# A change to a kernel

A Trainium2 kernel in Tile. Each change is traced through the code before it is run; then its result is given, and at the end why.

## The inputs

From the reference program:

~~~python
kernel_name = 'mk_conv_seq_d2_conv_nchw64_a5f704'
~~~

The reference program's inputs, by name, type and shape:

~~~text
x: float32 [8, 64, 64, 64]
L0_conv_wq: float32 [64, 64]
L0_conv_bq: float32 [64]
L0_conv_wk: float32 [64, 64]
L0_conv_bk: float32 [64]
L0_conv_wv: float32 [64, 64]
L0_conv_bv: float32 [64]
L1_conv_move1: float32 [1, 64, 1, 1]
L1_conv_w1: float32 [64, 64, 1, 1]
L1_conv_cb1: float32 [64]
L1_conv_gamma1: float32 [64]
L1_conv_beta1: float32 [64]
L1_conv_rm1: float32 [64]
L1_conv_rv1: float32 [64]
L1_conv_move3: float32 [1, 64, 1, 1]
L1_conv_w3: float32 [64, 64, 3, 3]
L1_conv_cb3: float32 [64]
L1_conv_gamma3: float32 [64]
L1_conv_beta3: float32 [64]
L1_conv_rm3: float32 [64]
L1_conv_rv3: float32 [64]
L1_conv_move5: float32 [1, 64, 1, 1]
L1_conv_w5: float32 [64, 64, 5, 5]
L1_conv_cb5: float32 [64]
L1_conv_gamma5: float32 [64]
L1_conv_beta5: float32 [64]
L1_conv_rm5: float32 [64]
L1_conv_rv5: float32 [64]
L1_conv_gw: float32 [64, 16]
L1_conv_gb: float32 [64]
~~~

## The kernel

This version passes the check below.

~~~python
from contextlib import ExitStack
import concourse.bass as bass
import concourse.tile as tile
from concourse import mybir
from concourse._compat import with_exitstack
from concourse.masks import make_identity
F32 = mybir.dt.float32
BF16 = mybir.dt.bfloat16
I32 = mybir.dt.int32
AF = mybir.ActivationFunctionType
ALU = mybir.AluOpType
AX = mybir.AxisListType
PSUM = bass.MemoryType.PSUM
P = 128
C = 64
HH = 64
N = HH * HH
KS = (1, 3, 5)
QB = 512
NQ = N // QB
NK = N // P
ROWS = QB // HH
H = C
BN_EPS = 1e-5
TAPS = [[(r, c) for r in range(k) for c in range(k)] for k in KS]
FIRST = [0, 1, 10, 35]
LOW, HIGH = 1e-20, 1e20
@with_exitstack
def conv_seq_kernel(ctx, tc, x, wq, wk, wv, vecs, w1, w3, w5, wtap, gw, out):
    nc = tc.nc
    n_pairs = x.shape[0] * x.shape[1] // P
    xf = x.rearrange("b c h w -> (b c) (h w)")
    of = out.rearrange("b c h w -> (b c) (h w)")
    img = [slice(0, C), slice(C, P)]
    cp = ctx.enter_context(tc.tile_pool(name="const", bufs=1))
    xp = ctx.enter_context(tc.tile_pool(name="xp", bufs=2))
    bp = ctx.enter_context(tc.tile_pool(name="blocks", bufs=10))
    ep = ctx.enter_context(tc.tile_pool(name="ep", bufs=4))
    fp = ctx.enter_context(tc.tile_pool(name="fp", bufs=1))
    sm = ctx.enter_context(tc.tile_pool(name="small", bufs=2))
    ps_s = ctx.enter_context(tc.tile_pool(name="ps_s", bufs=2, space=PSUM))
    ps_a = ctx.enter_context(tc.tile_pool(name="ps_a", bufs=1, space=PSUM))
    ps_m = ctx.enter_context(tc.tile_pool(name="ps_m", bufs=2, space=PSUM))
    def m_tile(name):
        return ps_m.tile([P, QB], F32, tag="m", name=name)
    def load_x(name, rows):
        xt = xp.tile([P, N], F32, tag="x", name=f"x_{name}")
        for c in range(4):
            nc.sync.dma_start(out=xt[:, bass.ts(c, N // 4)], in_=xf[rows, bass.ts(c, N // 4)])
        return xt
    wq_s = cp.tile([P, P], F32, tag="wq", name="wq_s")
    wk_s = cp.tile([P, P], F32, tag="wk", name="wk_s")
    wv_s = cp.tile([P, P], F32, tag="wv", name="wv_s")
    gw_s = cp.tile([P, P], F32, tag="gw", name="gw_s")
    vec = cp.tile([P, 21], F32, tag="vec", name="vec")
    for t, src in ((wq_s, wq), (wk_s, wk), (vec, vecs), (wv_s, wv)):
        nc.scalar.dma_start(out=t, in_=src)
    w_all = xp.tile([P, 35 * C], F32, tag="x", name="w_all")
    w_tap = xp.tile([P, FIRST[3], C], F32, tag="v", name="w_tap")
    xt = load_x("0", slice(0, P))
    taps = [slice(0, C), slice(C, 10 * C), slice(10 * C, 35 * C)]
    for n in (2, 1, 0):
        for h in range(2):
            nc.sync.dma_start(
                out=w_all[img[h], taps[n]], in_=(w1, w3, w5)[n].rearrange("o i a b -> o (i a b)")
            )
    for h in range(2):
        nc.sync.dma_start(out=w_tap[img[h]], in_=wtap)
    nc.sync.dma_start(out=gw_s, in_=gw)
    move, cb, gamma = vec[:, 0:3], vec[:, 3:6], vec[:, 6:9]
    beta, rm, rv = vec[:, 9:12], vec[:, 12:15], vec[:, 15:18]
    bq_s, bv_s, gb_s = vec[:, 18:19], vec[:, 19:20], vec[:, 20:21]
    ones = cp.tile([P, P], F32, tag="ones", name="ones")
    nc.vector.memset(ones, 1.0)
    ident = cp.tile([P, P], F32, tag="ident", name="ident")
    make_identity(nc, ident)
    wu = cp.tile([P, P], F32, tag="wu", name="wu")
    nc.gpsimd.memset(wu, 0.0)
    fit = cp.tile([P, 2, n_pairs * (NQ + 1)], F32, tag="fit", name="fit")
    lim = cp.tile([P, 2], F32, tag="lim", name="lim")
    nc.vector.memset(lim[:, 0:1], -LOW)
    nc.vector.memset(lim[:, 1:2], HIGH)
    wt = cp.tile([P, FIRST[3], C], BF16, tag="wt", name="wt")
    pads = [k // 2 for k in KS]
    sy = [[]] + [
        [cp.tile([P, HH + k - 1, HH + k - 1], BF16, tag=f"s{k}{o}", name=f"s{k}{o}") for o in range(2)]
        for k in KS[1:]
    ]
    for t, pad in [(t, pad) for ts, pad in zip(sy, pads) for t in ts]:
        nc.gpsimd.memset(t[:, 0:pad, :], 0.0)
        nc.gpsimd.memset(t[:, HH + pad :, :], 0.0)
        nc.gpsimd.memset(t[:, pad : HH + pad, 0:pad], 0.0)
        nc.gpsimd.memset(t[:, pad : HH + pad, HH + pad :], 0.0)
    mm = cp.tile([P, P], F32, tag="mm", name="mm")
    kb = cp.tile([P, 1], F32, tag="kb", name="kb")
    bv2 = cp.tile([P, 1], F32, tag="bv2", name="bv2")
    ngb = cp.tile([P, 1], F32, tag="ngb", name="ngb")
    inv = cp.tile([P, 3], F32, tag="inv", name="inv")
    def projections():
        t = m_tile("mm_p")
        nc.tensor.matmul(t[:, 0:P], wq_s, wk_s, start=True, stop=True)
        nc.tensor.matmul(t[:, P : P + 1], wk_s, bq_s, start=True, stop=True)
        nc.vector.tensor_copy(mm, t[:, 0:P])
        nc.vector.tensor_copy(kb, t[:, P : P + 1])
        nc.vector.tensor_scalar(bv2, bv_s, 2.0, None, ALU.mult)
        nc.vector.tensor_scalar(ngb, gb_s, -1.0, None, ALU.mult)
        nc.vector.tensor_scalar(inv, rv, BN_EPS, None, ALU.add)
        nc.scalar.activation(inv, inv, AF.Sqrt)
    sf = cp.tile([P, 3], F32, tag="sf", name="sf")
    nm = cp.tile([P, 3], F32, tag="nm", name="nm")
    def weight_mean(n):
        one = slice(n, n + 1)
        nc.vector.tensor_reduce(nm[:, one], w_all[:, taps[n]], AX.X, ALU.add, negate=True)
        nc.vector.tensor_scalar(nm[:, one], nm[:, one], 1.0 / (C * KS[n] ** 2), None, ALU.mult)
    def weight_scale(n):
        one = slice(n, n + 1)
        nc.vector.tensor_reduce(
            sf[:, one], w_all[:, taps[n]], AX.X, ALU.add, apply_absolute_value=True
        )
        nc.vector.tensor_scalar(sf[:, one], sf[:, one], 1.0 / (C * KS[n] ** 2), None, ALU.mult)
    scale = cp.tile([P, 3], F32, tag="scale", name="scale")
    sh3 = cp.tile([P, 3], F32, tag="sh3", name="sh3")
    shift = cp.tile([P, 1], F32, tag="shift", name="shift")
    def norms():
        nc.vector.reciprocal(inv, inv)
        nc.vector.tensor_tensor(inv, inv, gamma, ALU.mult)
        nc.vector.tensor_tensor(scale, inv, sf, ALU.mult)
        nc.vector.tensor_tensor(sh3, cb, rm, ALU.subtract)
        nc.vector.tensor_tensor(sh3, sh3, inv, ALU.mult)
        nc.vector.tensor_tensor(sh3, sh3, beta, ALU.add)
        nc.vector.tensor_reduce(shift, sh3, AX.X, ALU.add)
    diag = cp.tile([C, 3, C], F32, tag="diag", name="diag")
    nmb = cp.tile([P, 3, C], F32, tag="nmb", name="nmb")
    def mean_rows():
        for n in range(3):
            nc.vector.tensor_scalar(diag[:, n, :], ident[0:C, 0:C], nm[0:C, n : n + 1], None, ALU.mult)
    def mean_rows_out():
        pm = m_tile("nmb_p")
        nc.tensor.matmul(
            pm[:, 0 : 3 * C], ones[0:C, :], diag.rearrange("p n c -> p (n c)"), start=True, stop=True
        )
        nc.vector.tensor_copy(nmb, pm[:, 0 : 3 * C].rearrange("p (n c) -> p n c", c=C))
    def centre(n):
        ws = w_tap[:, FIRST[n] : FIRST[n + 1], :]
        nc.vector.tensor_tensor(
            ws, ws, nmb[:, n : n + 1, :].broadcast_to([P, len(TAPS[n]), C]), ALU.add
        )
    def weight_signs(n):
        nc.scalar.activation(
            wt[:, FIRST[n] : FIRST[n + 1], :], w_tap[:, FIRST[n] : FIRST[n + 1], :], AF.Sign
        )
    class Pair:
        def __init__(self, name, xt):
            self.name, self.x = name, xt
            self.xs = sm.tile([P, 4], F32, tag="xs", name=f"xs_{name}")
            self.q, self.x2, self.s, self.y1, self.z, self.acc = {}, {}, {}, {}, {}, {}
            self.es, self.r = {}, {}
        def tile(self, pool, tag, i, shape=(P, QB), dtype=F32):
            return pool.tile(list(shape), dtype, tag=tag, name=f"{tag}_{self.name}_{i}")
        def mean_part(self, c):
            nc.vector.tensor_reduce(self.xs[:, c : c + 1], self.x[:, bass.ts(c, N // 4)], AX.X, ALU.add)
        def mean_scores(self):
            self.pm = m_tile(f"pm_{self.name}")
            for c in range(4):
                nc.tensor.matmul(
                    self.pm[:, 0:1], mm, self.xs[:, c : c + 1], start=(c == 0), stop=(c == 3)
                )
        def mean_scores_out(self):
            self.mx = self.tile(sm, "mx", 0, (P, 1))
            nc.vector.tensor_scalar(self.mx, self.pm[:, 0:1], 1.0 / N, None, ALU.mult)
            self.nmx = self.tile(sm, "nmx", 0, (P, 1))
            nc.vector.tensor_scalar(self.nmx, self.pm[:, 0:1], -1.0 / N, None, ALU.mult)
        def value_weights(self):
            self.v = self.tile(xp, "v", 0, (P, NK, P))
            wx = self.wx = self.tile(sm, "wx", 0, (P, C + 1))
            for b in range(2):
                nc.vector.tensor_copy(wx[img[b], 0:C], wv_s[img[b], img[b]])
            nc.vector.tensor_tensor(wx[:, C : C + 1], self.mx, kb, ALU.add)
        def values(self, g, unary=True):
            pv = ps_s.tile([P, 2, QB], F32, tag="s", name=f"pv_{self.name}_{g}")
            w = C + 1
            for i in range(4):
                for h in range(2):
                    for b in range(2):
                        nc.tensor.matmul(
                            pv[img[h], b, i * w : (i + 1) * w],
                            self.x[img[b], bass.ds((4 * g + i) * P + h * H, H)],
                            self.wx[img[b], :],
                            start=True,
                            stop=True,
                        )
            pvv = pv[:, :, 0 : 4 * w].rearrange("p b (t c) -> p b t c", c=w)
            nc.scalar.copy(
                self.v[:, 4 * g : 4 * g + 4, :].rearrange("p t (b c) -> p b t c", b=2),
                pvv[:, :, :, 0:C],
            )
            if unary:
                if g == 0:
                    self.eu = self.tile(sm, "eu", 0, (P, 2, NK))
                nc.scalar.activation(
                    self.eu[:, :, 4 * g : 4 * g + 4], pvv[:, :, :, C], AF.Exp
                )
        def unary_part(self, g):
            t = self.tile(sm, "cl", g)
            tv = t.rearrange("p (t b c) -> p b t c", b=2, c=C)
            nc.vector.tensor_tensor(
                tv,
                self.v[:, 4 * g : 4 * g + 4, :].rearrange("p t (b c) -> p b t c", b=2),
                self.eu[:, :, 4 * g : 4 * g + 4].unsqueeze(3).broadcast_to([P, 2, 4, C]),
                ALU.mult,
            )
            if g == 0:
                self.vu = t
            else:
                if g == 1:
                    old, self.vu = self.vu, self.tile(fp, "vu", 0)
                else:
                    old = self.vu
                nc.vector.tensor_tensor(self.vu, old, t, ALU.add)
        def unary_sum(self):
            su = self.tile(sm, "su2", 0, (P, 2))
            nc.vector.tensor_reduce(su, self.eu, AX.X, ALU.add)
            self.eub = self.tile(sm, "cl", "s")[:, 0:P]
            for b in range(2):
                nc.vector.tensor_scalar(self.eub[:, img[b]], ones[:, 0:C], su[:, b : b + 1], None, ALU.mult)
        def unary_end(self):
            po = self.po = m_tile(f"po_{self.name}")
            for t in range(4):
                nc.tensor.matmul(
                    po[:, 0:1], self.vu[:, bass.ts(t, P)], ones[:, 0:1], start=(t == 0), stop=(t == 3)
                )
            nc.tensor.matmul(po[:, 1:2], self.eub, ones[:, 0:1], start=True, stop=True)
        def unary_out(self):
            su = self.tile(sm, "su", 0, (P, 1))
            nc.vector.reciprocal(su, self.po[:, 1:2])
            self.check(su, n_pairs * NQ + int(self.name))
            self.ou = self.tile(sm, "ou", 0, (P, 1))
            nc.vector.scalar_tensor_tensor(self.ou, self.po[:, 0:1], su, bv2, ALU.mult, ALU.add)
        def shifted_unary(self):
            u = self.tile(sm, "u", 0, (P, 1))
            nc.vector.tensor_tensor(u, self.mx, kb, ALU.add)
            for b in range(2):
                nc.vector.tensor_scalar(wu[img[b], img[b]], ones[img[b], 0:C], u[img[b]], None, ALU.mult)
            us = self.tile(sm, "us", 0, (P, NQ))
            ux = self.tile(sm, "ux", 0, (P, NQ))
            um = self.tile(sm, "um", 0, (P, NQ))
            def logits(nb, again):
                pu = m_tile(f"pu_{self.name}_{nb}_{again}")
                nc.tensor.matmul(pu, wu, self.x[:, bass.ts(nb, QB)], start=True, stop=True)
                return pu
            for nb in range(NQ):
                nc.vector.tensor_reduce(um[:, nb : nb + 1], logits(nb, 0), AX.X, ALU.max)
            top = self.tile(sm, "top", 0, (P, 1))
            nc.vector.tensor_reduce(top, um, AX.X, ALU.max, negate=True)
            for nb in range(NQ):
                one = slice(nb, nb + 1)
                eu = self.tile(sm, "cl", f"e{nb}")
                nc.scalar.activation(eu, logits(nb, 1), AF.Exp, bias=top, accum_out=us[:, one])
                nc.vector.scalar_tensor_tensor(
                    eu, eu, 1.0, self.x[:, bass.ts(nb, QB)], ALU.mult, ALU.mult, accum_out=ux[:, one]
                )
            su = self.tile(sm, "su", 1, (P, 1))
            xu = self.tile(sm, "xu", 0, (P, 1))
            nc.vector.tensor_reduce(su, us, AX.X, ALU.add)
            nc.vector.tensor_reduce(xu, ux, AX.X, ALU.add)
            nc.vector.reciprocal(su, su)
            nc.vector.tensor_tensor(xu, xu, su, ALU.mult)
            po = m_tile(f"pw_{self.name}")
            nc.tensor.matmul(po[:, 0:1], wv_s, xu, start=True, stop=True)
            self.ou = self.tile(sm, "ou", 0, (P, 1))
            nc.vector.tensor_tensor(self.ou, po[:, 0:1], bv2, ALU.add)
        def check(self, r, i, sides=(0, 1)):
            w = r.shape[-1]
            for side in sides:
                junk = self.tile(sm, "ck", f"{i}_{side}", dtype=BF16)
                nc.scalar.activation(
                    junk[:, 0:w],
                    r,
                    AF.Sign,
                    bias=lim[:, side : side + 1],
                    scale=1.0 - 2.0 * side,
                    accum_out=fit[:, side, i : i + 1],
                )
        def query_tiles(self, qb):
            self.pq = [m_tile(f"pq{b}_{self.name}_{qb}") for b in range(2)]
        def queries(self, qb, b):
            nc.tensor.matmul(
                self.pq[b][img[b], :],
                mm[img[b], img[b]],
                self.x[img[b], bass.ts(qb, QB)],
                start=True,
                stop=True,
            )
        def queries_out(self, qb):
            q = self.q[qb] = self.tile(sm, "q", qb)
            nc.vector.tensor_scalar(q[img[0]], self.pq[0][img[0]], self.mx[img[0]], None, ALU.subtract)
            nc.scalar.activation(q[img[1]], self.pq[1][img[1]], AF.Identity, bias=self.nmx[img[1]])
        def scores(self, qb, j, neg=None):
            ps = ps_s.tile([P, 2, QB], F32, tag="s", name=f"ps_{self.name}_{qb}_{j}")
            for h in range(2):
                for b in range(2):
                    nc.tensor.matmul(
                        ps[img[h], b, :],
                        self.x[img[b], bass.ds(j * P + h * H, H)],
                        self.q[qb][img[b], :],
                        start=True,
                        stop=neg is None,
                    )
            if neg is not None:
                for b in range(2):
                    nc.tensor.matmul(ps[:, b, :], ones[img[b], :], neg[img[b], :], start=False, stop=True)
            e = ep.tile([P, 2, QB], F32, tag="e", name=f"e_{self.name}_{qb}_{j}")
            nc.scalar.activation(e, ps, AF.Exp, scale=1.0 / 8.0)
            return e
        def weighted(self, qb, j, e):
            if j == 0:
                self.acc[qb] = ps_a.tile([P, 2, QB], F32, tag="acc", name=f"acc_{self.name}_{qb}")
            for b in range(2):
                for h in range(2):
                    nc.tensor.matmul(
                        self.acc[qb][img[b], h, :],
                        self.v[img[h], j, img[b]],
                        e[img[h], b, :],
                        start=(j == 0),
                        stop=(j == NK - 1),
                    )
        def summed(self, qb, j, e):
            if j == 0:
                self.first = e
            elif j == 1:
                self.es[qb] = self.tile(sm, "es", qb, (P, 2, QB))
                nc.vector.tensor_tensor(self.es[qb], self.first, e, ALU.add)
            else:
                nc.vector.tensor_tensor(self.es[qb], self.es[qb], e, ALU.add)
        def weighted_out(self, qb):
            acc = self.acc[qb]
            self.acc[qb] = self.tile(fp, "o", qb, (P, 2, QB))
            nc.scalar.copy(self.acc[qb], acc)
        def sums(self, qb):
            self.sums_p = m_tile(f"su_{self.name}_{qb}")
            es = self.es.pop(qb)
            for b in range(2):
                for h in range(2):
                    i = 2 * b + h
                    nc.tensor.matmul(
                        self.sums_p[32 * i : 32 * i + 32, 0 : QB // 2],
                        ones[:, 0:32],
                        es[:, b, bass.ts(h, QB // 2)],
                        start=True,
                        stop=True,
                        tile_position=(0, 32 * i),
                    )
        def reciprocals(self, qb, part):
            if part == 0:
                self.rc = self.tile(fp, "rc", qb, (P, QB // 2))
            c = bass.ts(part, P)
            nc.vector.reciprocal(self.rc[:, c], self.sums_p[:, c])
        def spread(self, qb):
            self.r[qb] = self.tile(fp, "r", qb)
            for b in range(2):
                for s in range(2):
                    for h in range(2):
                        i, o = C * b + 32 * h, C * b + 32 * s
                        nc.sync.dma_start(
                            out=self.r[qb][o : o + 32, bass.ts(h, QB // 2)], in_=self.rc[i : i + 32, :]
                        )
        def sums_wide(self, qb):
            self.sums_p = m_tile(f"su_{self.name}_{qb}")
            es = self.es.pop(qb)
            for b in range(2):
                nc.tensor.matmul(self.sums_p[img[b], :], ones[:, 0:C], es[:, b, :], start=True, stop=True)
        def reciprocals_wide(self, qb, part):
            if part == 0:
                self.r[qb] = self.tile(fp, "r", qb)
            c = bass.ts(part, P)
            nc.vector.reciprocal(self.r[qb][:, c], self.sums_p[:, c])
        def added(self, qb):
            self.x2[qb] = self.tile(bp, "x2", qb)
            nc.vector.tensor_tensor(self.x2[qb], self.acc[qb][:, 0, :], self.acc[qb][:, 1, :], ALU.add)
        def finish(self, qb, cols=slice(0, QB)):
            x2 = self.x2[qb][:, cols]
            nc.vector.tensor_tensor(x2, x2, self.r[qb][:, cols], ALU.mult)
            nc.vector.scalar_tensor_tensor(
                x2, x2, self.ou, self.x[:, bass.ts(qb, QB)][:, cols], ALU.add, ALU.add
            )
        def check_block(self, qb, side):
            self.check(self.rc, int(self.name) * NQ + qb, (side,))
        def signs(self, qb):
            y = self.y1[qb] = [
                sm.tile([p, QB], BF16, tag=f"y{p}", bufs=4, name=f"y{p}_{self.name}_{qb}") for p in (P, C)
            ]
            nc.scalar.activation(y[0], self.x2[qb], AF.Sign, bias=move[:, 0:1])
            nc.sync.dma_start(out=y[1], in_=y[0][img[1], :])
        def signs_wide(self, qb, n, r0=0, r1=ROWS):
            pad, w = pads[n], HH + KS[n] - 1
            rows = slice(qb * ROWS + r0 + pad, qb * ROWS + r1 + pad)
            nc.scalar.activation(
                sy[n][0][:, rows, pad : pad + HH],
                self.x2[qb][:, r0 * HH : r1 * HH].rearrange("p (h w) -> p h w", w=HH),
                AF.Sign,
                bias=move[:, n : n + 1],
            )
            for b in range(2):
                nc.sync.dma_start(out=sy[n][1][img[1 - b], rows, :], in_=sy[n][0][img[b], rows, :])
        def conv_tap(self, qb, b, h, n, i, first, last):
            if n == 0:
                data = self.y1[qb][b][img[0], :].rearrange("p (h w) -> p h w", w=HH)
            else:
                r, c = TAPS[n][i]
                data = sy[n][h ^ b][img[h], bass.ds(qb * ROWS + r, ROWS), c : c + HH]
            nc.tensor.matmul(
                self.z[qb][n][h][img[b], :].rearrange("p (h w) -> p h w", w=HH),
                wt[img[h], FIRST[n] + i, :],
                data,
                start=first,
                stop=last,
            )
        def convs_out(self, qb):
            z = self.z.pop(qb)
            s = self.s[qb]
            for n in (1, 2):
                for h in range(2):
                    gap = dict(accum_out=self.gap[:, qb : qb + 1]) if (n, h) == (2, 1) else {}
                    nc.vector.scalar_tensor_tensor(
                        s, z[n][h], scale[:, n : n + 1], s, ALU.mult, ALU.add, **gap
                    )
        def conv_first_out(self, qb):
            z = self.z[qb]
            s = self.s[qb] = self.tile(bp, "sb", qb)
            nc.scalar.activation(s, z[0][0], AF.Identity, bias=shift, scale=scale[:, 0:1])
            if qb == 0:
                self.gap = self.tile(sm, "gap", 0, (P, NQ))
        def gate_mean(self):
            self.ga = self.tile(sm, "ga", 0, (P, 1))
            nc.vector.tensor_reduce(self.ga, self.gap, AX.X, ALU.add)
        def gate(self):
            pg = m_tile(f"pg_{self.name}")
            nc.tensor.matmul(pg[:, 0:1], gw_s, self.ga, start=True, stop=True)
            self.gt = self.tile(sm, "gt", 0, (P, 1))
            nc.scalar.activation(self.gt, pg[:, 0:1], AF.Exp, bias=ngb, scale=-1.0 / N)
            nc.vector.tensor_scalar(self.gt, self.gt, 1.0, None, ALU.add)
            nc.vector.reciprocal(self.gt, self.gt)
        def store(self, qb, rows):
            s = self.s.pop(qb)
            nc.vector.scalar_tensor_tensor(s, s, self.gt, self.x2.pop(qb), ALU.mult, ALU.add)
            nc.sync.dma_start(out=of[rows, bass.ts(qb, QB)], in_=s)
    def mix(q, c, two1, two2):
        seqs = {}
        for b in range(2):
            own, copy = [], []
            if q is not None:
                own += ["q", None, None, None]
            if c is not None:
                t3, t5 = [[(n, i) for i in range(KS[n] ** 2)] for n in (1, 2)]
                n_own = (25 + 9 + 1 + len(own)) // 2 - len(own) - 4 - (b == 0)
                e = [7 - len(own), 7] if q is not None else [6, 6]
                t5 = [t5[0:n_own], t5[n_own:]]
                for half, seq, some in ((0, own, t3[0:4]), (1, copy, t3[4:])):
                    one = [(0, 0)] if half == b else []
                    if two1 is misc_banks:
                        seq += one + t5[half] + some
                    else:
                        seq += t5[half][0 : e[half]] + some[0:4] + one + some[4:] + t5[half][e[half] :]
            seqs[b, b], seqs[b, 1 - b] = own, copy
        if c is not None:
            p, qb = c
            p.z[qb] = {}
            new = {0: one_bank, 1: two1, 2: two2}
        if q is not None:
            q[0].query_tiles(q[1])
        last = {}
        for key, seq in seqs.items():
            for at, t in enumerate(seq):
                if t not in ("q", None):
                    last[key, t[0]] = at
        begun = set()
        for at in range(max(len(seq) for seq in seqs.values())):
            for (b, h), seq in sorted(seqs.items(), key=lambda item: (item[0][0] != item[0][1], item[0])):
                t = seq[at] if at < len(seq) else None
                if t is None:
                    continue
                if t == "q":
                    q[0].queries(q[1], b)
                    continue
                n, i = t
                if n not in p.z[qb]:
                    p.z[qb][n] = new[n](f"z{n}_{p.name}_{qb}")
                p.conv_tap(qb, b, h, n, i, (b, h, n) not in begun, at == last[(b, h), n])
                begun.add((b, h, n))
            if q is not None and at == 3:
                q[0].queries_out(q[1])
            if c is not None and at == max(last[(b, 0), 0] for b in range(2)):
                p.conv_first_out(qb)
        if c is not None:
            p.convs_out(qb)
    def one_bank(name):
        return [m_tile(name)]
    def banks(pool, tag):
        def two(name):
            t = pool.tile([P, 2, QB], F32, tag=tag, name=name)
            return [t[:, 0, :], t[:, 1, :]]
        return two
    acc_banks, score_banks = banks(ps_a, "acc"), banks(ps_s, "s")
    def misc_banks(name):
        return [m_tile(f"{name}_{h}") for h in range(2)]
    def rows_of(pr):
        return slice(pr * P, (pr + 1) * P)
    def attend(pairs):
        pending = None
        n_blocks = n_pairs * NQ
        def block(g):
            return pairs[g // NQ], g % NQ
        def plan(g):
            at = {}
            def put(i, f, *a):
                at.setdefault(i, []).append((f, a))
            pr, qb = divmod(g, NQ)
            def nx():
                return pairs[pr + 1]
            if g >= 1:
                p, b = block(g - 1)
                put(0, p.weighted_out, b)
            if qb == 3 and pr >= 1:
                put(0, pairs[pr - 1].gate)
            if qb == 4 and pr + 1 < n_pairs:
                put(0, lambda: nx().mean_scores())
                put(0, lambda: nx().mean_scores_out())
                put(1, lambda: nx().value_weights())
            if qb == 0 and pr >= 1 or g == 1:
                put(0, pairs[g // NQ].unary_end)
                put(0, pairs[g // NQ].unary_out)
            if g == 2:
                put(0, mean_rows_out)
            def both():
                q = block(g + 1) if g + 1 < n_blocks else None
                mix(q, block(g - 3) if g >= 3 else None, acc_banks, score_banks)
            put(0, both)
            if g >= 1:
                put(0, p.sums, b)
                for part in range(2):
                    put(4 + 2 * part, p.reciprocals, b, part)
                put(7, p.spread, b)
                put(8, p.check_block, b, 0)
                put(10, p.check_block, b, 1)
                put(10, p.added, b)
                put(12, p.finish, b)
                put(15, p.signs_wide, b, 2)
                put(17, p.signs_wide, b, 1)
                put(19, p.signs, b)
            if qb == 2 and pr >= 1:
                put(20, pairs[pr - 1].gate_mean)
            if qb == 3 and pr >= 1:
                for i in range(NQ):
                    put(3 + 3 * i, pairs[pr - 1].store, i, rows_of(pr - 1))
            if g == 0:
                for i in range(NQ):
                    put(max(4 * i - 1, 0), pairs[0].values, i)
                    put(4 * i + 1, pairs[0].unary_part, i)
                put(31, pairs[0].unary_sum)
                for i, n in enumerate((2, 1, 0)):
                    put(8 + 8 * i, weight_mean, n)
                    put(12 + 8 * i, weight_scale, n)
            if g == 1:
                put(10, norms)
                put(11, mean_rows)
            if g == 2:
                for n in range(3):
                    put(12 + 5 * n, centre, n)
                    put(14 + 5 * n, weight_signs, n)
            if pr + 1 < n_pairs:
                if qb == 2:
                    def begin():
                        pairs[pr + 1] = Pair(str(pr + 1), load_x(str(pr + 1), rows_of(pr + 1)))
                    put(1, begin)
                if qb == 3:
                    for c in range(4):
                        put(14 + 4 * c, lambda c=c: nx().mean_part(c))
                if qb >= 4:
                    for h in range(2):
                        i = 2 * (qb - 4) + h
                        put(14 + 8 * h, lambda i=i: nx().values(i))
                        put(17 + 8 * h, lambda i=i: nx().unary_part(i))
                    if qb == NQ - 1:
                        put(28, lambda: nx().unary_sum())
            if g == n_blocks - 1:
                put(26, mix, None, block(n_blocks - 3), misc_banks, score_banks)
            return at
        for g in range(n_blocks):
            pr, qb = divmod(g, NQ)
            at = plan(g)
            p = pairs[pr]
            for j in range(NK):
                new = (p, qb, j, p.scores(qb, j))
                if pending is not None:
                    pending[0].weighted(*pending[1:])
                    pending[0].summed(*pending[1:])
                for f, a in at.pop(j, ()):
                    f(*a)
                pending = new
            assert not at, at.keys()
        pending[0].weighted(*pending[1:])
        pending[0].summed(*pending[1:])
        p, b = pairs[-1], NQ - 1
        p.weighted_out(b)
        p.sums_wide(b)
        p.added(b)
        half = ROWS // 2
        for h in range(2):
            for part in (2 * h, 2 * h + 1):
                p.reciprocals_wide(b, part)
            p.finish(b, bass.ts(h, QB // 2))
            for n in (2, 1):
                p.signs_wide(b, n, h * half, (h + 1) * half)
        p.signs(b)
        p.check(p.r[b], n_blocks - 1)
        mix(None, (p, b - 1), acc_banks, score_banks)
        mix(None, (p, b), score_banks, acc_banks)
        p.gate_mean()
        p.gate()
        for i in range(NQ):
            p.store(i, rows_of(n_pairs - 1))
    with tc.manual_schedule():
        projections()
        first = Pair("0", xt)
        for c in range(4):
            first.mean_part(c)
        first.mean_scores()
        first.mean_scores_out()
        mix((first, 0), None, None, None)
        first.value_weights()
        attend([first] + [None] * (n_pairs - 1))
    nb_ = sm.tile([P, 1], F32, tag="nb", name="nb")
    nc.vector.tensor_reduce(nb_, fit, AX.XY, ALU.add)
    nc.vector.tensor_scalar(nb_, nb_, n_pairs * (NQ * QB + 2.0) + QB, None, ALU.is_equal)
    pb = m_tile("pb")
    nc.tensor.matmul(pb[:, 0:1], ones, nb_, start=True, stop=True)
    good = sm.tile([P, 1], I32, tag="good", name="good")
    nc.vector.tensor_copy(good, pb[:, 0:1])
    n_good = nc.values_load(good[0:1, 0:1])
    with tc.If(n_good < P):
        neg = sm.tile([P, QB], F32, tag="neg", bufs=1, name="neg")
        nc.vector.memset(neg, 0.0)
        with tc.For_i(0, n_pairs * P, P) as row:
            rows = bass.ds(row, P)
            p = Pair("g", load_x("g", rows))
            for c in range(4):
                p.mean_part(c)
            p.mean_scores()
            p.mean_scores_out()
            p.value_weights()
            p.shifted_unary()
            for g in range(NQ):
                p.values(g, unary=False)
            for qb in range(NQ):
                mix((p, qb), None, None, None)
                for h in range(QB // P):
                    part = sm.tile([P, 2, NQ], F32, tag="part", name=f"part_{qb}_{h}")
                    for kb_ in range(NQ):
                        ps = ps_s.tile([P, 2, QB], F32, tag="s", name=f"px_{qb}_{h}_{kb_}")
                        for b in range(2):
                            nc.tensor.matmul(
                                ps[:, b, :],
                                p.q[qb][img[b], bass.ts(h, P)],
                                p.x[img[b], bass.ts(kb_, QB)],
                                start=True,
                                stop=True,
                            )
                        nc.vector.tensor_reduce(part[:, :, kb_], ps, AX.X, ALU.max)
                    nm = sm.tile([P, 2], F32, tag="nmx", name=f"nmx_{qb}_{h}")
                    nc.vector.tensor_reduce(nm, part, AX.X, ALU.max, negate=True)
                    pn = m_tile(f"pn_{qb}_{h}")
                    for b in range(2):
                        nc.tensor.matmul(
                            pn[C * b : C * b + 1, 0:P], nm[:, b : b + 1], ident, start=True, stop=True
                        )
                        nc.vector.tensor_copy(
                            neg[C * b : C * b + 1, bass.ts(h, P)], pn[C * b : C * b + 1, 0:P]
                        )
                for j in range(NK):
                    e = p.scores(qb, j, neg)
                    p.weighted(qb, j, e)
                    p.summed(qb, j, e)
                p.weighted_out(qb)
                p.sums_wide(qb)
                for part in range(4):
                    p.reciprocals_wide(qb, part)
                p.added(qb)
                p.finish(qb)
            for qb in range(NQ):
                for n in (1, 2):
                    p.signs_wide(qb, n)
            for qb in range(NQ):
                p.signs(qb)
                mix(None, (p, qb), acc_banks, score_banks)
            p.gate_mean()
            p.gate()
            for qb in range(NQ):
                p.store(qb, rows)
def kernel(**inputs):
    import numpy as np
    import concourse.bacc as bacc
    from concourse.bass_utils import run_bass_kernel_spmd
    def twice(w):
        a, b = w.shape
        z = np.zeros((2 * a, 2 * b), w.dtype)
        z[:a, :b] = w
        z[a:, b:] = w
        return z
    def conv(name):
        return np.asarray(inputs["L1_conv_" + name])
    lin = {n: np.asarray(inputs["L0_conv_" + n]) for n in ("wq", "wk", "wv", "bq", "bv")}
    groups = 4
    cg = C // groups
    order = np.arange(C).reshape(cg, groups).T.reshape(C)
    gw, gb = conv("gw"), conv("gb")
    gate_w = np.zeros((C, C), gw.dtype)
    for new, old in enumerate(order):
        g = old // cg
        gate_w[g * cg : (g + 1) * cg, new] = gw[old]
    cols = [conv(f"{n}{k}").reshape(C) for n in ("move", "cb", "gamma", "beta", "rm", "rv") for k in KS]
    cols += [lin["bq"], lin["bv"], gb[order]]
    vecs = np.stack(cols, axis=1)
    wtap = np.concatenate(
        [conv(f"w{k}").transpose(1, 2, 3, 0).reshape(C, k * k, C) for k in KS], axis=1
    )
    arrays = {
        "x": np.asarray(inputs["x"]),
        "wq": twice(lin["wq"]),
        "wk": twice(lin["wk"]),
        "wv": twice(lin["wv"].T),
        "vecs": np.concatenate([vecs, vecs], axis=0),
        "w1": conv("w1"),
        "w3": conv("w3"),
        "w5": conv("w5"),
        "wtap": wtap,
        "gw": twice(gate_w),
    }
    arrays = {f"in_{n}": np.ascontiguousarray(a) for n, a in arrays.items()}
    nc = bacc.Bacc("TRN2", target_bir_lowering=False, num_devices=1)
    args = [
        nc.dram_tensor(n, a.shape, mybir.dt.from_np(a.dtype), kind="ExternalInput").ap()
        for n, a in arrays.items()
    ]
    res = nc.dram_tensor("out", arrays["in_x"].shape, F32, kind="ExternalOutput").ap()
    with tile.TileContext(nc) as tc:
        conv_seq_kernel(tc, *args, res)
    r = run_bass_kernel_spmd(nc, [arrays], core_ids=[0])
    return r.results[0]["out"]
~~~

## The check

Each version is built for the chip and then run in the instruction-level simulator with its race detector on. The run must end, and the outputs must be finite and agree with the reference within bounds. A version can fail by a data race, a semaphore race, a deadlock, NaN or inf, wrong values, a read of memory that it has not written, or a refusal by the build. The simulator fills memory that was never written with NaN and refuses most reads of bytes that still belong to an earlier tile. Tile gives a tile its slot at its first write; tiles of one tag take their slots in the order in which the code first writes them, while other ready work may be reordered; a deadlock over slots is found when the kernel is built.

## Change 1, to the kernel above

~~~diff
--- before.py
+++ after.py
@@ -53,7 +53,7 @@
     wv_s = cp.tile([P, P], F32, tag="wv", name="wv_s")
     gw_s = cp.tile([P, P], F32, tag="gw", name="gw_s")
     vec = cp.tile([P, 21], F32, tag="vec", name="vec")
-    for t, src in ((wq_s, wq), (wk_s, wk), (vec, vecs), (wv_s, wv)):
+    for t, src in ((vec, vecs), (wq_s, wq), (wk_s, wk), (wv_s, wv)):
         nc.scalar.dma_start(out=t, in_=src)
     w_all = xp.tile([P, 35 * C], F32, tag="x", name="w_all")
     w_tap = xp.tile([P, FIRST[3], C], F32, tag="v", name="w_tap")
@@ -77,7 +77,7 @@
     wu = cp.tile([P, P], F32, tag="wu", name="wu")
     nc.gpsimd.memset(wu, 0.0)
     fit = cp.tile([P, 2, n_pairs * (NQ + 1)], F32, tag="fit", name="fit")
-    lim = cp.tile([P, 2], F32, tag="lim", name="lim")
+    lim = cp.tile([P, 3], F32, tag="lim", name="lim")
     nc.vector.memset(lim[:, 0:1], -LOW)
     nc.vector.memset(lim[:, 1:2], HIGH)
     wt = cp.tile([P, FIRST[3], C], BF16, tag="wt", name="wt")
@@ -96,16 +96,24 @@
     bv2 = cp.tile([P, 1], F32, tag="bv2", name="bv2")
     ngb = cp.tile([P, 1], F32, tag="ngb", name="ngb")
     inv = cp.tile([P, 3], F32, tag="inv", name="inv")
-    def projections():
+    def warm(n):
+        t = ps_s.tile([P, 2, QB], F32, tag="s", name=f"warm_{n}")[:, 0, :]
+        for _ in range(n):
+            nc.tensor.matmul(t[:, 0:P], ones, ones, start=True, stop=True)
+    def projection():
         t = m_tile("mm_p")
         nc.tensor.matmul(t[:, 0:P], wq_s, wk_s, start=True, stop=True)
-        nc.tensor.matmul(t[:, P : P + 1], wk_s, bq_s, start=True, stop=True)
-        nc.vector.tensor_copy(mm, t[:, 0:P])
-        nc.vector.tensor_copy(kb, t[:, P : P + 1])
+        nc.scalar.copy(mm, t[:, 0:P])
+    def key_bias():
+        t = m_tile("kb_p")
+        nc.tensor.matmul(t[:, 0:1], wk_s, bq_s, start=True, stop=True)
+        nc.vector.tensor_copy(kb, t[:, 0:1])
+    def vectors():
+        nc.vector.tensor_scalar(inv, rv, BN_EPS, None, ALU.add)
         nc.vector.tensor_scalar(bv2, bv_s, 2.0, None, ALU.mult)
         nc.vector.tensor_scalar(ngb, gb_s, -1.0, None, ALU.mult)
-        nc.vector.tensor_scalar(inv, rv, BN_EPS, None, ALU.add)
         nc.scalar.activation(inv, inv, AF.Sqrt)
+        nc.scalar.activation(lim[:, 2:3], ones[:, 0:1], AF.Exp)
     sf = cp.tile([P, 3], F32, tag="sf", name="sf")
     nm = cp.tile([P, 3], F32, tag="nm", name="nm")
     def weight_mean(n):
@@ -153,10 +161,15 @@
         def __init__(self, name, xt):
             self.name, self.x = name, xt
             self.xs = sm.tile([P, 4], F32, tag="xs", name=f"xs_{name}")
-            self.q, self.x2, self.s, self.y1, self.z, self.acc = {}, {}, {}, {}, {}, {}
-            self.es, self.r = {}, {}
+            self.q, self.x2, self.s, self.y1, self.acc = {}, {}, {}, {}, {}
+            self.es, self.r, self.joint = {}, {}, None
         def tile(self, pool, tag, i, shape=(P, QB), dtype=F32):
             return pool.tile(list(shape), dtype, tag=tag, name=f"{tag}_{self.name}_{i}")
+        def mean_part_scalar(self, c):
+            junk = ep.tile([P, N // 4], F32, tag="e", name=f"mean_{self.name}_{c}")
+            nc.scalar.activation(
+                junk, self.x[:, bass.ts(c, N // 4)], AF.Identity, accum_out=self.xs[:, c : c + 1]
+            )
         def mean_part(self, c):
             nc.vector.tensor_reduce(self.xs[:, c : c + 1], self.x[:, bass.ts(c, N // 4)], AX.X, ALU.add)
         def mean_scores(self):
@@ -281,8 +294,8 @@
                     scale=1.0 - 2.0 * side,
                     accum_out=fit[:, side, i : i + 1],
                 )
-        def query_tiles(self, qb):
-            self.pq = [m_tile(f"pq{b}_{self.name}_{qb}") for b in range(2)]
+        def query_tiles(self, qb, two=None):
+            self.pq = (two or misc_banks)(f"pq_{self.name}_{qb}")
         def queries(self, qb, b):
             nc.tensor.matmul(
                 self.pq[b][img[b], :],
@@ -332,10 +345,11 @@
                 nc.vector.tensor_tensor(self.es[qb], self.first, e, ALU.add)
             else:
                 nc.vector.tensor_tensor(self.es[qb], self.es[qb], e, ALU.add)
-        def weighted_out(self, qb):
+        def weighted_out(self, qb, parts=(slice(0, QB),)):
             acc = self.acc[qb]
             self.acc[qb] = self.tile(fp, "o", qb, (P, 2, QB))
-            nc.scalar.copy(self.acc[qb], acc)
+            for c in parts:
+                nc.scalar.copy(self.acc[qb][:, :, c], acc[:, :, c])
         def sums(self, qb):
             self.sums_p = m_tile(f"su_{self.name}_{qb}")
             es = self.es.pop(qb)
@@ -369,14 +383,17 @@
             es = self.es.pop(qb)
             for b in range(2):
                 nc.tensor.matmul(self.sums_p[img[b], :], ones[:, 0:C], es[:, b, :], start=True, stop=True)
-        def reciprocals_wide(self, qb, part):
-            if part == 0:
+        def reciprocals_wide(self, qb, cols):
+            if cols.start == 0:
                 self.r[qb] = self.tile(fp, "r", qb)
-            c = bass.ts(part, P)
-            nc.vector.reciprocal(self.r[qb][:, c], self.sums_p[:, c])
-        def added(self, qb):
-            self.x2[qb] = self.tile(bp, "x2", qb)
-            nc.vector.tensor_tensor(self.x2[qb], self.acc[qb][:, 0, :], self.acc[qb][:, 1, :], ALU.add)
+            for a in range(cols.start, cols.stop, P):
+                c = slice(a, min(a + P, cols.stop))
+                nc.vector.reciprocal(self.r[qb][:, c], self.sums_p[:, c])
+        def added(self, qb, cols=slice(0, QB)):
+            if cols.start == 0:
+                self.x2[qb] = self.tile(bp, "x2", qb)
+            acc = self.acc[qb]
+            nc.vector.tensor_tensor(self.x2[qb][:, cols], acc[:, 0, cols], acc[:, 1, cols], ALU.add)
         def finish(self, qb, cols=slice(0, QB)):
             x2 = self.x2[qb][:, cols]
             nc.vector.tensor_tensor(x2, x2, self.r[qb][:, cols], ALU.mult)
@@ -385,12 +402,22 @@
             )
         def check_block(self, qb, side):
             self.check(self.rc, int(self.name) * NQ + qb, (side,))
-        def signs(self, qb):
-            y = self.y1[qb] = [
-                sm.tile([p, QB], BF16, tag=f"y{p}", bufs=4, name=f"y{p}_{self.name}_{qb}") for p in (P, C)
-            ]
-            nc.scalar.activation(y[0], self.x2[qb], AF.Sign, bias=move[:, 0:1])
-            nc.sync.dma_start(out=y[1], in_=y[0][img[1], :])
+        def join(self):
+            y = [self.tile(sm, "cl", f"j{p}", (P, 2 * QB), BF16) for p in (P, C)]
+            self.joint = y, self.tile(sm, "es", "j", (P, 2 * QB))
+            for i in range(2):
+                cols = bass.ts(i, QB)
+                self.y1[NQ - 2 + i] = [t[:, cols] for t in y]
+                self.s[NQ - 2 + i] = self.joint[1][:, cols]
+        def signs(self, qb, r0=0, r1=ROWS):
+            if qb not in self.y1:
+                self.y1[qb] = [
+                    sm.tile([p, QB], BF16, tag=f"y{p}", bufs=4, name=f"y{p}_{self.name}_{qb}")
+                    for p in (P, C)
+                ]
+            y, cols = self.y1[qb], slice(r0 * HH, r1 * HH)
+            nc.scalar.activation(y[0][:, cols], self.x2[qb][:, cols], AF.Sign, bias=move[:, 0:1])
+            nc.sync.dma_start(out=y[1][img[0], cols], in_=y[0][img[1], cols])
         def signs_wide(self, qb, n, r0=0, r1=ROWS):
             pad, w = pads[n], HH + KS[n] - 1
             rows = slice(qb * ROWS + r0 + pad, qb * ROWS + r1 + pad)
@@ -402,37 +429,50 @@
             )
             for b in range(2):
                 nc.sync.dma_start(out=sy[n][1][img[1 - b], rows, :], in_=sy[n][0][img[b], rows, :])
-        def conv_tap(self, qb, b, h, n, i, first, last):
+        def rows(self, qb):
+            return qb * ROWS, ROWS, self.y1[qb], qb
+        def joint_rows(self, r0, r1, i):
+            y = [t[:, r0 * HH : r1 * HH] for t in self.joint[0]]
+            return N // HH - 2 * ROWS + r0, r1 - r0, y, NQ - 2 + i
+        def conv_tap(self, rows, z, b, h, n, i, first, last):
+            r0, nr, y, _ = rows
             if n == 0:
-                data = self.y1[qb][b][img[0], :].rearrange("p (h w) -> p h w", w=HH)
+                data = y[b][img[0], :].rearrange("p (h w) -> p h w", w=HH)
             else:
                 r, c = TAPS[n][i]
-                data = sy[n][h ^ b][img[h], bass.ds(qb * ROWS + r, ROWS), c : c + HH]
+                data = sy[n][h ^ b][img[h], bass.ds(r0 + r, nr), c : c + HH]
             nc.tensor.matmul(
-                self.z[qb][n][h][img[b], :].rearrange("p (h w) -> p h w", w=HH),
+                z[n][h][img[b], 0 : nr * HH].rearrange("p (h w) -> p h w", w=HH),
                 wt[img[h], FIRST[n] + i, :],
                 data,
                 start=first,
                 stop=last,
             )
-        def convs_out(self, qb):
-            z = self.z.pop(qb)
+        def convs_out(self, rows, z, n):
+            r0, nr, _, col = rows
+            w = nr * HH
+            qb, at = divmod(r0 * HH, QB)
+            if n == 0:
+                if qb not in self.s:
+                    self.s[qb] = self.tile(bp, "sb", qb)
+                if qb == 0:
+                    self.gap = self.tile(sm, "gap", 0, (P, NQ + 1))
             s = self.s[qb]
-            for n in (1, 2):
-                for h in range(2):
-                    gap = dict(accum_out=self.gap[:, qb : qb + 1]) if (n, h) == (2, 1) else {}
-                    nc.vector.scalar_tensor_tensor(
-                        s, z[n][h], scale[:, n : n + 1], s, ALU.mult, ALU.add, **gap
-                    )
-        def conv_first_out(self, qb):
-            z = self.z[qb]
-            s = self.s[qb] = self.tile(bp, "sb", qb)
-            nc.scalar.activation(s, z[0][0], AF.Identity, bias=shift, scale=scale[:, 0:1])
-            if qb == 0:
-                self.gap = self.tile(sm, "gap", 0, (P, NQ))
+            if self.joint is not None and qb >= NQ - 2:
+                s, at = self.joint[1], at + (qb - NQ + 2) * QB
+            s = s[:, at : at + w]
+            if n == 0:
+                nc.scalar.activation(s, z[0][0][:, 0:w], AF.Identity, bias=shift, scale=scale[:, 0:1])
+                return
+            for h in range(2):
+                gap = dict(accum_out=self.gap[:, col : col + 1]) if (n, h) == (2, 1) else {}
+                nc.vector.scalar_tensor_tensor(
+                    s, z[n][h][:, 0:w], scale[:, n : n + 1], s, ALU.mult, ALU.add, **gap
+                )
         def gate_mean(self):
             self.ga = self.tile(sm, "ga", 0, (P, 1))
-            nc.vector.tensor_reduce(self.ga, self.gap, AX.X, ALU.add)
+            some = NQ + (self.joint is not None)
+            nc.vector.tensor_reduce(self.ga, self.gap[:, 0:some], AX.X, ALU.add)
         def gate(self):
             pg = m_tile(f"pg_{self.name}")
             nc.tensor.matmul(pg[:, 0:1], gw_s, self.ga, start=True, stop=True)
@@ -440,10 +480,10 @@
             nc.scalar.activation(self.gt, pg[:, 0:1], AF.Exp, bias=ngb, scale=-1.0 / N)
             nc.vector.tensor_scalar(self.gt, self.gt, 1.0, None, ALU.add)
             nc.vector.reciprocal(self.gt, self.gt)
-        def store(self, qb, rows):
+        def store(self, qb, rows, queue=nc.sync):
             s = self.s.pop(qb)
             nc.vector.scalar_tensor_tensor(s, s, self.gt, self.x2.pop(qb), ALU.mult, ALU.add)
-            nc.sync.dma_start(out=of[rows, bass.ts(qb, QB)], in_=s)
+            queue.dma_start(out=of[rows, bass.ts(qb, QB)], in_=s)
     def mix(q, c, two1, two2):
         seqs = {}
         for b in range(2):
@@ -463,8 +503,8 @@
                         seq += t5[half][0 : e[half]] + some[0:4] + one + some[4:] + t5[half][e[half] :]
             seqs[b, b], seqs[b, 1 - b] = own, copy
         if c is not None:
-            p, qb = c
-            p.z[qb] = {}
+            p, rows = c
+            z, name = {}, f"{p.name}_{rows[0]}"
             new = {0: one_bank, 1: two1, 2: two2}
         if q is not None:
             q[0].query_tiles(q[1])
@@ -483,16 +523,17 @@
                     q[0].queries(q[1], b)
                     continue
                 n, i = t
-                if n not in p.z[qb]:
-                    p.z[qb][n] = new[n](f"z{n}_{p.name}_{qb}")
-                p.conv_tap(qb, b, h, n, i, (b, h, n) not in begun, at == last[(b, h), n])
+                if n not in z:
+                    z[n] = new[n](f"z{n}_{name}")
+                p.conv_tap(rows, z, b, h, n, i, (b, h, n) not in begun, at == last[(b, h), n])
                 begun.add((b, h, n))
             if q is not None and at == 3:
                 q[0].queries_out(q[1])
             if c is not None and at == max(last[(b, 0), 0] for b in range(2)):
-                p.conv_first_out(qb)
+                p.convs_out(rows, z, 0)
         if c is not None:
-            p.convs_out(qb)
+            p.convs_out(rows, z, 1)
+            p.convs_out(rows, z, 2)
     def one_bank(name):
         return [m_tile(name)]
     def banks(pool, tag):
@@ -510,6 +551,8 @@
         n_blocks = n_pairs * NQ
         def block(g):
             return pairs[g // NQ], g % NQ
+        def rows(g):
+            return pairs[g // NQ], pairs[g // NQ].rows(g % NQ)
         def plan(g):
             at = {}
             def put(i, f, *a):
@@ -533,7 +576,7 @@
                 put(0, mean_rows_out)
             def both():
                 q = block(g + 1) if g + 1 < n_blocks else None
-                mix(q, block(g - 3) if g >= 3 else None, acc_banks, score_banks)
+                mix(q, rows(g - 3) if g >= 3 else None, acc_banks, score_banks)
             put(0, both)
             if g >= 1:
                 put(0, p.sums, b)
@@ -583,7 +626,9 @@
                     if qb == NQ - 1:
                         put(28, lambda: nx().unary_sum())
             if g == n_blocks - 1:
-                put(26, mix, None, block(n_blocks - 3), misc_banks, score_banks)
+                put(1, pairs[-1].join)
+                put(22, lambda: mix(None, rows(n_blocks - 3), misc_banks, score_banks))
+                put(27, lambda: mix(None, (pairs[-1], pairs[-1].joint_rows(0, 6, 0)), misc_banks, score_banks))
             return at
         for g in range(n_blocks):
             pr, qb = divmod(g, NQ)
@@ -601,32 +646,42 @@
         pending[0].weighted(*pending[1:])
         pending[0].summed(*pending[1:])
         p, b = pairs[-1], NQ - 1
-        p.weighted_out(b)
+        parts = [(0, 5), (5, ROWS)]
+        p.weighted_out(b, [slice(r0 * HH, r1 * HH) for r0, r1 in parts])
         p.sums_wide(b)
-        p.added(b)
-        half = ROWS // 2
-        for h in range(2):
-            for part in (2 * h, 2 * h + 1):
-                p.reciprocals_wide(b, part)
-            p.finish(b, bass.ts(h, QB // 2))
+        warm(26)
+        for r0, r1 in parts:
+            cols = slice(r0 * HH, r1 * HH)
+            p.added(b, cols)
+            p.reciprocals_wide(b, cols)
+            p.finish(b, cols)
             for n in (2, 1):
-                p.signs_wide(b, n, h * half, (h + 1) * half)
-        p.signs(b)
+                p.signs_wide(b, n, r0, r1)
+            p.signs(b, r0, r1)
         p.check(p.r[b], n_blocks - 1)
-        mix(None, (p, b - 1), acc_banks, score_banks)
-        mix(None, (p, b), score_banks, acc_banks)
+        mix(None, (p, p.joint_rows(6, 11, 1)), acc_banks, score_banks)
+        mix(None, (p, p.joint_rows(11, 16, 2)), score_banks, acc_banks)
         p.gate_mean()
         p.gate()
         for i in range(NQ):
-            p.store(i, rows_of(n_pairs - 1))
+            p.store(i, rows_of(n_pairs - 1), nc.sync if i % 2 == 0 else nc.scalar)
     with tc.manual_schedule():
-        projections()
         first = Pair("0", xt)
-        for c in range(4):
-            first.mean_part(c)
+        vectors()
+        warm(11)
+        first.mean_part(0)
+        first.mean_part_scalar(1)
+        projection()
+        first.mean_part(2)
+        first.mean_part_scalar(3)
+        first.query_tiles(0, score_banks)
+        for b in range(2):
+            first.queries(0, b)
+        warm(8)
         first.mean_scores()
         first.mean_scores_out()
-        mix((first, 0), None, None, None)
+        first.queries_out(0)
+        key_bias()
         first.value_weights()
         attend([first] + [None] * (n_pairs - 1))
     nb_ = sm.tile([P, 1], F32, tag="nb", name="nb")
@@ -682,8 +737,7 @@
                     p.summed(qb, j, e)
                 p.weighted_out(qb)
                 p.sums_wide(qb)
-                for part in range(4):
-                    p.reciprocals_wide(qb, part)
+                p.reciprocals_wide(qb, slice(0, QB))
                 p.added(qb)
                 p.finish(qb)
             for qb in range(NQ):
@@ -691,7 +745,7 @@
                     p.signs_wide(qb, n)
             for qb in range(NQ):
                 p.signs(qb)
-                mix(None, (p, qb), acc_banks, score_banks)
+                mix(None, (p, p.rows(qb)), acc_banks, score_banks)
             p.gate_mean()
             p.gate()
             for qb in range(NQ):
~~~

### Trace

1. Hunks in order.
 - The `vec` load moves first on the scalar queue. `lim` becomes `[P, 3]`.
 - `projections` is split into `warm` (tag `s`), `projection` (tag `m`, copy on ScalarE), `key_bias` (tag `m`) and `vectors`.
 - `Pair` loses `z` and gains `joint` and `mean_part_scalar` (tag `e`).
 - `query_tiles` takes a bank chooser. `weighted_out`, `reciprocals_wide`, `added` and `signs` take column ranges.
 - `join` places two tiles in tag `cl` and one in tag `es`. `rows` and `joint_rows` describe a convolution's rows. `conv_tap` and `convs_out` take `rows, z`; `gap` has NQ+1 columns.
 - `store` takes a queue, `mix` keeps `z` locally, the last block and tail are regrouped as 6+5+5 rows, the prologue is reordered, and the fallback calls are adapted.

2. Names. Is anything left that uses `self.z`, `block` as a mix argument, or the old `reciprocals_wide(qb, part)`? The two mixes in `plan` use `rows(...)` or `joint_rows`; the fallback uses `p.rows(qb)` and `slice(0, QB)`. `misc_banks` inside `query_tiles` is a local of the kernel function and is bound before the first call. `queue=nc.sync` is evaluated in the class body, where `nc` is already bound. No stale name remains.

3. Prologue, tag `s` (2 slots). First writes: `warm(11)` slot 0, `pq_0_0` slot 1, `warm(8)` slot 0 again, then the first score tile. Slot 1 is freed by `queries_out(0)`, issued before `attend`. Warm tiles have no reader, so only their matmuls hold them. `ones` is memset before its use by `warm`. No cycle.

4. Prologue, tag `m` (2 slots): `mm_p`, `pm_0`, `kb_p`. `mm_p` is freed by `nc.scalar.copy(mm, t[:, 0:P])`, before `kb_p` is written. `mm` is written before `queries` and `mean_scores` read it; `kb` is written before `value_weights` reads it. `queries_out` has VectorE reading bank 0 and ScalarE bank 1 of the pair, so the two engines do not share a bank.

5. `mean_part_scalar` writes 1024 fp32 = 4096 bytes to an `e` slot, the size of the usual `[P, 2, QB]`. Does the accumulator output need a prior zero? `check` writes `fit` the same way with no memset, and the count at the end depends on an overwrite; `xs` columns 1 and 3 therefore get plain sums. Columns 0 and 2 come from VectorE. All four are written before `mean_scores`. The Trainium skill's ScalarE tables page describes this output as the sum of fp32 results along the free dim.

6. `vectors`: `lim[:, 2:3]` receives exp(1.0). `check` reads only `lim[:, side : side + 1]` for sides 0 and 1, so the limits are intact. `inv` is written before Sqrt.

7. `join` runs at step 1 of the last block. `cl` has 2 slots of 2048 bytes; `[P, 1024]` bf16 is 2048 bytes, so neither the tag nor its padding grows. Does another `cl` tile want a slot while both are held? `unary_part` and `unary_sum` run only for `pr + 1 < n_pairs` or at g == 0, and their readers finished in `unary_end`. The fallback's `cl` tiles come after the last joint convolution. Closed.

8. `es` tag, 2 slots of 4096 bytes. First writes: es[6] in block 6, es[7] at step 2 of block 7 (from the pending j = 1), then the joint tile at step 27 by `convs_out(..., 0)`. es[6] was last read by `p.sums` at step 0 of block 7. The joint tile's slot is thus free although its `tile()` call precedes that of es[7], because the slot comes at first write. es[7] stays in its own slot until `sums_wide`.

9. Joint rows. `joint_rows(0, 6, 0)`: r0 = 64-16+0 = 48, columns 0:384. The 5×5 taps reach image row 53+2 = 55, the last row of block 6, written by `signs_wide` at steps 15 and 17. `signs(6)` at step 19 precedes step 27. `joint_rows(6, 11, 1)`: rows 54..58 reach row 60; tail part (0, 5) gives rows 56..60. Its y columns 384:704 are within 0:512 plus 512:832. `joint_rows(11, 16, 2)`: rows 59..63, reaching the zero pad. Every byte has a writer.

10. `convs_out` for these: starts 3072, 3456 and 3776 give (6, 0), (6, 384), (7, 192); with the joint shift they become 0, 384, 704, of widths 384, 320, 320. They tile 0..1024 exactly. `s[6]` and `s[7]` already exist, so no spare `sb` tile is made. Gap columns are 6, 7, 8 and `some` = 9. For earlier pairs `joint` is None and 8 columns are summed, all written. Block 5 at step 22 has qb = 5 and takes the ordinary path with `y1[5]`, set at block 6.

11. PSUM for step 22 and step 27 with `misc_banks`: the z0 taps lead each sequence, `convs_out(rows, z, 0)` reads z0 right after, and only later do the 3×3 taps write two `m` tiles. Two slots suffice. `sums_p` of block 6 was read by steps 4 and 6. z2 takes an `s` slot whose Exp reader was already issued, and `convs_out` comes before the next score tile that reuses it.

12. Does a partial bank write upset accumulation? The PSUM page says the first matmul clears bits over the whole bank by quadrant. Each z[n][h] owns a bank, b selects separate quadrants, and the first tap per (b, h, n) has `start=True` over the same 0:nr*64 columns as its later taps. No interference.

13. Tail. acc[7] is copied in two column parts, so the `acc` slot frees. `warm(26)` takes one `s` slot. `reciprocals_wide(0:320)` covers 0:128, 128:256, 256:320; `(320:512)` covers 320:448, 448:512. `r` and `x2` are created only at start 0. The joint-1 mix uses `acc` and `s`; joint-2 uses `s` and then `acc` after joint-1's 3×3 outputs were read. Each wait is on earlier-issued work. The `fit` total is unchanged: still 512 per block, and 1024 for the last.

14. Stores alternate sync and scalar queues to disjoint columns of `of`; s[6] and s[7] are joint slices, gated in place after `gate`. Should the fallback run, it rewrites `out` from sync; Tile tracks each DMA with semaphores, so queue choice alone gives no order to lose.

15. Space. Per partition, padded to 32 bytes, with `fit` taken at four pairs: const ≈46,784, xp 65,536, blocks 40,960, ep 16,384, fp 9,216, small ≈31,100; about 209,980 of about 208 KiB. Growth is 64 bytes: `gap` goes from 32 to 64 bytes in two slots, and `lim` stays within 32. It fits.

16. Weighing: no fault followed to failure. The riskiest new access is joint-1's read of rows through image row 60 after only the first tail part, closed by `parts = [(0, 5), (5, ROWS)]`; next is the shared `es` slot, closed by `p.sums` at step 0. The forecast is a pass, with the reordered prologue and slot sharing as residual risk.

Verdict before the run: it passes the check (chance of passing: 88 in 100).

### Result

The version passed the check. It also gave the right result on a Trainium2 chip.

## Why change 1 passed

A near version deadlocked:

~~~text
DeadlockException: Deadlock detected!
Tile warm_8_186 (needed by I-187, InstMatmult from kernel.py::102) is waiting for a slot of tag 'm' of pool 'ps_m' (bufs=2); all of that tag's slots are held by pq0_0_0_182, pq1_0_0_183.
If the tiles on a line above must be live at the same time, raise bufs= for their tag or give some of them another tag.
  line 799, in kernel: with tile.TileContext(nc) as tc:
~~~

From that version to this one:

~~~diff
--- before.py
+++ after.py
@@ -98,5 +98,5 @@
     inv = cp.tile([P, 3], F32, tag="inv", name="inv")
     def warm(n):
-        t = m_tile(f"warm_{n}")
+        t = ps_s.tile([P, 2, QB], F32, tag="s", name=f"warm_{n}")[:, 0, :]
         for _ in range(n):
             nc.tensor.matmul(t[:, 0:P], ones, ones, start=True, stop=True)
@@ -295,6 +295,6 @@
                     accum_out=fit[:, side, i : i + 1],
                 )
-        def query_tiles(self, qb):
-            self.pq = [m_tile(f"pq{b}_{self.name}_{qb}") for b in range(2)]
+        def query_tiles(self, qb, two=None):
+            self.pq = (two or misc_banks)(f"pq_{self.name}_{qb}")
         def queries(self, qb, b):
             nc.tensor.matmul(
@@ -675,5 +675,5 @@
         first.mean_part(2)
         first.mean_part_scalar(3)
-        first.query_tiles(0)
+        first.query_tiles(0, score_banks)
         for b in range(2):
             first.queries(0, b)
~~~

The easiest place to break was the prologue, where the query banks stay live across other PSUM work. `first.queries(0, b)` writes them, but their readers in `first.queries_out(0)` come after `warm(8)`, `mean_scores()` and `mean_scores_out()`. They cannot simply move up: `queries_out` reads `self.mx` and `self.nmx`, which come from `pm_0`, a tile of tag `m`.

The near version put both query tiles and `warm_8` in tag `m` of `ps_m`, with `bufs=2`. The message names the pair: `warm_8_186` waits while `pq0_0_0_182` and `pq1_0_0_183` hold every slot. Moving the warm tile alone would have left `pm_0` needing that same tag (not run).

Here `first.query_tiles(0, score_banks)` places both banks in one tile of tag `s`, and `warm` uses `s` too. `warm_11` and then `warm_8` take one `s` slot, the query tile the other, and the first score tile waits only on matmuls or on `queries_out`. `mm_p`, `pm_0` and `kb_p` have tag `m` to themselves; `nc.scalar.copy(mm, t[:, 0:P])` frees the slot that `kb_p` needs.

The rule, from the message and the code: under `tc.manual_schedule()` a tile cannot be first written while every slot of its tag is held, and in the near version the release needed later instructions. The pass in the simulator and on the chip covers the inputs run.

The trace in hindsight. Steps 3 and 4 decided it, following tags `s` and `m` through the prologue. Step 16 nevertheless ranked the convolution's row read as riskiest, not the query banks.

Step 13 is false: "joint-2 uses `s` and then `acc`". `mix` begins with `t5[half][0 : e[half]]`, so n = 2 is first and takes `two2`, here `acc_banks`; the 3×3 taps then take `s`. Joint-1's n = 1 outputs are read first, so the `acc` slot is free and the conclusion stands.

Two smaller slips change nothing. Step 2 counts two mixes in `plan`; there are three, in `both` and at steps 22 and 27, and all use `rows(...)` or `joint_rows`. Step 11 says that the z0 taps lead each sequence; `one` is empty unless `half == b`, so they lead only the two sequences with h = 0.

Step 15's terms recount, with `small` at 31,040 and the total at 209,920 bytes. The result settles the joint `es` slot and the build's space question.

To carry over. When a reordered prologue under a manual schedule keeps PSUM tiles live across later matmuls, list every tile of that tag first written before their readers, including tiles those readers depend on, and compare the number that must be held at the same time with `bufs`.
